# A change to a kernel

A Trainium2 kernel in raw Bass. Each change is traced through the code before it is run; then its result is given, and at the end why.

## The inputs

From the reference program:

~~~python
kernel_name = 'mk_adj_resnorm_d4_adj_r2_917f06'
~~~

The reference program's inputs, by name, type and shape:

~~~text
x: float32 [2048, 64]
adj: float32 [2048, 2048]
L0_gnn_W: float32 [128, 64]
L0_gnn_b: float32 [64]
L1_gnn_t: float32 [1]
L1_gnn_B: float32 [64, 64]
L1_gnn_W1: float32 [65, 128]
L1_gnn_b1: float32 [128]
L1_gnn_W2: float32 [128, 64]
L1_gnn_b2: float32 [64]
L2_gnn_weight: float32 [64, 64]
L2_gnn_bias: float32 [64]
L3_gnn_kernel: float32 [64, 64]
L3_gnn_bias: float32 [64]
~~~

## The kernel

This version passes the check below. Parts that the changes do not touch are left out, as marked.

~~~python
from contextlib import ExitStack
import numpy as np
import concourse.bass as bass
from concourse import mybir
ALU = mybir.AluOpType
ACT = mybir.ActivationFunctionType
AX_X = mybir.AxisListType.X
F32 = mybir.dt.float32
F16 = mybir.dt.float16
BF16 = mybir.dt.bfloat16
I32 = mybir.dt.int32
I16 = mybir.dt.int16
U16 = mybir.dt.uint16
RMAX = bass.bass_isa.ReduceOp.max
P = 128
QD = 32
NQ = P // QD
CW = 512
NEIGHBOURS = 100
LN_EPS = 1e-5
CENTRED = ("b1", "W2", "BT", "WL2", "b2", "b3", "K")
WCOLS = {"WA": 64, "b0": 64, "WB": 64, "W1": 128, **{name: 64 for name in CENTRED}, "I": 64,
         "w1t": 1, "h_bias": 1, "t": 1}
NBLOCKS = 16
CCOLS = {"ident": P, "paired": P, "own": QD, "base": NBLOCKS * QD, "spread": P, "count": NQ * QD, "each": 1}
def column_ranges(widths):
    at, out = 0, {}
    for name, w in widths.items():
        out[name] = (at, at + w)
        at += w
    return out, at
def gnn_kernel(nc, x, adj, wpack, cpack, out):
    N, D = x.shape
    NB = N // P
    NE = N // CW
    NR = NB // NE
    QROWS = N // NQ
    SLOTS = 4
    ALL_SLOTS = 2 * SLOTS
    WR, WTOT = column_ranges(WCOLS)
    CR, CTOT = column_ranges(CCOLS)
    PART_SCALE = [None, 4096.0, 4096.0, 16384.0]
    SUM_SCALE = [None, 1 / 4096.0, 2.0 ** (127 - NEIGHBOURS) / 4096.0, 1 / 16384.0]
    with ExitStack() as ctx:
        def sb(name, shape, dt):
            return ctx.enter_context(nc.sbuf_tensor(name, shape, dt))
        def psum(name, shape, dt):
            return ctx.enter_context(nc.psum_tensor(name, shape, dt))
        def sem(name):
            return ctx.enter_context(nc.semaphore(name))
        stage = sb("stage", [P, SLOTS, NQ, QROWS], F32)
        AT = sb("AT", [P, NB, NE, CW], BF16)
        WT = sb("WT", [P, NE, NB, CW], I16)
        XP = sb("XP", [P, 2, NB, 2 * D], F16)
        X = sb("X", [P, NB, D], F32)
        Z = sb("Z", [P, NB, D], F32)
        XB = sb("XB", [P, NB, D], F32)
        weights = sb("weights", [P, WTOT], F32)
        cb = sb("cb", [P, CTOT], BF16)
        diag = sb("diag", [P, NB, P], F16)
        cnt = sb("cnt", [P, NR, NQ, QD], BF16)
        later = sb("later", [P, 2, CW], BF16)
        sum0 = sb("sum0", [P, 2, CW], F32)
        t = sb("t", [P, NB, D], F32)
        v = sb("v", [P, NB, D + 1], F32)
# ... lines 66 to 86 left out
        inv = sb("inv", [P, NB], F32)
        xs = sb("xs", [P, 8], F32)
        xt0 = diag[:].rearrange("p c n -> p (c n)").bitcast(F32).rearrange("p (k n) -> p k n", k=2)
        sumL, xtL, hid = stage[:, 0], stage[:, 2], stage[:, 3]
        ZP = Z[:].rearrange("p c f -> p (c f)").bitcast(F16).rearrange("p (c f) -> p c f", c=NB)
        psC = psum("psC", [P, NQ, CW], F32)
        psS = psum("psS", [P, CW], F32)
        psN = psum("psN", [P, CW], F32)
        psX = psum("psX", [P, CW], F32)
        psH = psum("psH", [P, CW], F32)
# ... lines 97 to 99 left out
        weights_loaded = sem("weights_loaded")
        filled = [sem(f"filled{i}") for i in range(ALL_SLOTS)]
        transposed = sem("transposed")
        h_bias_ready = sem("h_bias_ready")
        xmax_ready = sem("xmax_ready")
        xmax_all = sem("xmax_all")
        scale_ready = sem("scale_ready")
        inverse_ready = sem("inverse_ready")
# ... lines 108 to 114 left out
        spread_taken = sem("spread_taken")
# ... lines 116 to 122 left out
        deg_taken = sem("deg_taken")
# ... lines 124 to 129 left out
        sum_taken = sem("sum_taken")
        xt_ready = sem("xt_ready")
        xt_taken = sem("xt_taken")
        hid_ready = sem("hid_ready")
        hid_taken = sem("hid_taken")
        z_ready = sem("z_ready")
        z_taken = sem("z_taken")
        dz_ready = sem("dz_ready")
        dense_ready = sem("dense_ready")
        dense_taken = sem("dense_taken")
# ... lines 140 to 159 left out
        def W(name, upto=None):
            return weights[:, WR[name][0]:WR[upto or name][1]]
        def C(name):
            return cb[:, CR[name][0]:CR[name][1]]
        def chunk(e, n=1):
            return slice(NR * e, NR * (e + n))
        def layer_chunk(l, e):
            return NE * l + e
        def parts_count(l, e):
            return 1 if l == 0 else 2 + layer_chunk(l - 1, e)
        def per_node(row):
            return row.unsqueeze(2).to_broadcast([P, row.shape[1], D])
        def per_feature(row, n=NR):
            return row.unsqueeze(1).to_broadcast([P, n, D])
        def natural(cols):
            return cols.rearrange("p (k b h) -> p k h b", b=QD, h=2)
        def sum_bank(l, e):
            if l == 0:
                return psS[:]
            return (psN[:], psS[:])[e % 2] if l == 1 else (psN[:], psC[:, 2], psC[:, 3], psS[:])[e]
        def z_bank(e):
            return (psN[:], psS[:])[e % 2]
        def deg_bank(e):
            return psH if e == 0 else psX
        def dense_bank(l, e):
            if l == 0:
                return psH[:]
            return (psH[:], psH[:], psX[:], psH[:])[e] if l == 1 else (psH[:], psX[:], psC[:, 0], psC[:, 1])[e]
        def turn_bank(e):
            return psC[:, e % 2]
        PAIRS = NQ // 2
        STEPS = NE * NR
        def slot_of(m):
            return m if m < 8 else m - 8 if m < 12 else m - 6 if m < 14 else m - 14
        def fills_before(m):
            return sum(slot_of(k) == slot_of(m) for k in range(m))
        def slot(s):
            if s < SLOTS:
                return stage[:, s]
            flat = WT[:, s // 2].rearrange("p k n -> p (k n)").bitcast(F32)
            return flat[:, (s % 2) * N:(s % 2 + 1) * N].rearrange("p (Q j) -> p Q j", Q=NQ)
# ... lines 201 to 203 left out
        def store(queue, h, q):
            cs = chunk(2 * h, 2)
            queue.dma_start(od[q][:, cs], X[QD * q:QD * (q + 1), cs]).then_inc(stored, 16)
# ... lines 207 to 209 left out
            def load_lower(m):
                if m >= ALL_SLOTS:
                    sp.wait_ge(transposed, m - 8 + 1 if m < 12 else m - 6 + 1)
                for q in range(NQ // 2):
                    sp.dma_start(slot(slot_of(m))[QD * q:QD * (q + 1)], ad[m, q]
                                 ).then_inc(filled[slot_of(m)], 16)
# ... lines 216 to 234 left out
        def _(pool):
            steps = [0]
            def step(ins):
                steps[0] += 1
                ins.then_inc(pool_step, 1)
                pool.wait_ge(pool_step, steps[0])
            def square_relu(e):
                pool.wait_ge(y_ready, e + 1)
                ye = v[:, chunk(e), 0:D]
                nc.gpsimd.tensor_tensor(X[:, chunk(e)], ye, ye, ALU.mult).then_inc(ysq_ready, 1)
            def centre_relu(e):
                pool.wait_ge(ymean_ready, e + 1)
                ye = v[:, chunk(e), 0:D]
                step(nc.gpsimd.tensor_tensor(ye, ye, per_node(ymean[:, chunk(e)]), ALU.add))
            def combine(e):
                te = t[:, chunk(e)]
                pool.wait_ge(ssroot_ready, e + 1)
                step(nc.gpsimd.tensor_tensor(te, v[:, chunk(e), 0:D], per_node(ssroot[:, chunk(e)]), ALU.mult))
                step(nc.gpsimd.tensor_tensor(te, te, XB[:, chunk(e)], ALU.add))
                nc.gpsimd.tensor_tensor(X[:, chunk(e)], te, te, ALU.mult).then_inc(tsq_ready, 1)
            def scale_rows(e):
                pool.wait_ge(root_ready, e + 1)
                nc.gpsimd.tensor_tensor(X[:, chunk(e)], t[:, chunk(e)], per_node(root[:, e, 0]), ALU.mult
                                        ).then_inc(x_ready, 1)
            def add_bias(e):
                pool.wait_ge(z_taken, e + 1)
                nc.gpsimd.tensor_tensor(Z[:, chunk(e)], Z[:, chunk(e)], per_feature(W("b0")), ALU.add
                                        ).then_inc(z_biased, 1)
            def weigh(e):
                pool.wait_ge(deg_taken, e + 1)
                pool.wait_ge(z_biased, e + 1)
                nc.gpsimd.tensor_tensor(Z[:, chunk(e)], Z[:, chunk(e)], per_node(degp[:, chunk(e)]),
                                        ALU.mult).then_inc(dz_ready, 1)
            def l2_root(e):
                pool.wait_ge(ss_ready, e + 1)
                nc.gpsimd.tensor_tensor(ssroot[:, chunk(e)], ss[:, chunk(e)], power[:, 0, 0:NR],
                                        ALU.pow).then_inc(ssroot_ready, 1)
            def var_root(l, e):
                pool.wait_ge(var_ready, layer_chunk(l, e) + 1)
                n = 2 if l == 2 else 1
                nc.gpsimd.tensor_tensor(root[:, e, 0:n], var[:, e, 0:n], power[:, 0:n, 0:NR],
                                        ALU.pow).then_inc(root_ready, 1)
            def diagonals(e):
                pool.wait_ge(deg_taken, e + 1)
                nc.gpsimd.tensor_tensor(diag[:, chunk(e)], C("paired").unsqueeze(1).to_broadcast([P, NR, P]),
                                        ndeg[:, chunk(e)].unsqueeze(2).to_broadcast([P, NR, P]), ALU.mult
                                        ).then_inc(diag_ready, 1)
            def residual(l, e):
                pool.wait_ge(x_ready, layer_chunk(l - 1, e) + 1)
                if l == 1 and e == 0:
                    pool.wait_ge(centred, 1)
                nc.gpsimd.tensor_tensor(XB[:, chunk(e)], X[:, chunk(e)], per_feature(W(f"b{l}")),
                                        ALU.add).then_inc(xb_ready, 1)
            def norm_root(h):
                pool.wait_ge(n2_ready, h + 1)
                cs = chunk(2 * h, 2)
                nc.gpsimd.tensor_tensor(nroot[:, cs], n2[:, cs], power[:, 1, 0:2 * NR], ALU.pow
                                        ).then_inc(nroot_ready, 1)
            nc.gpsimd.memset(power[:, 0], -0.5)
            nc.gpsimd.memset(v[:, :, D:D + 1], LN_EPS)
            nc.gpsimd.memset(power[:, 1], 0.5).then_inc(power_ready, 1)
            pool.wait_ge(power_ready, 1)
            pool.wait_ge(xmax_ready, 1)
            nc.gpsimd.partition_all_reduce(xs[:, 1:2], xs[:, 0:1], P, RMAX).then_inc(xmax_all, 1)
            pool.wait_ge(xmean_ready, 1)
            nc.gpsimd.tensor_tensor(XB[:], X[:], per_node(xmean[:]), ALU.add).then_inc(xc_ready, 1)
            pool.wait_ge(own_weights_loaded, 16)
            add_bias(0)
            weigh(0)
            for e in range(1, NE):
                add_bias(e)
            pool.wait_ge(xc_ready, 1)
            pool.wait_ge(consts_loaded, 16)
            for e in range(NE - 2):
                square_relu(e)
                centre_relu(e)
                l2_root(e)
                combine(e)
                var_root(0, e)
                scale_rows(e)
                weigh(e + 1)
                diagonals(e)
                residual(1, e)
            diagonals(2)
# ... lines 319 to 323 left out
            var_root(0, 3)
            pool.wait_ge(parts_ready, parts_count(1, 3))
            residual(1, 2)
            residual(1, 3)
# ... lines 328 to 339 left out
        def _(act):
            def load_upper(m):
                if m >= ALL_SLOTS:
                    act.wait_ge(transposed, m - 8 + 1 if m < 12 else m - 6 + 1)
                for q in range(NQ // 2, NQ):
                    act.dma_start(slot(slot_of(m))[QD * q:QD * (q + 1)], ad[m, q]
                                  ).then_inc(filled[slot_of(m)], 16)
            def split_high():
                act.wait_ge(inverse_ready, 1)
                nc.scalar.activation(XP[:, 0, :, 0:D], X[:], ACT.Copy, scale=xs[:, 4:5]).then_inc(high_ready, 1)
            def take_z(e):
                act.wait_ge(z_ready, e + 1)
                nc.scalar.activation(Z[:, chunk(e)], z_bank(e)[:, 0:NR * D].rearrange("p (r f) -> p r f", r=NR),
                                     ACT.Copy).then_inc(z_taken, 1)
            def take_xt(l, e):
                act.wait_ge(xt_ready, NE * l + e + 1)
                if l == 0 and e == 0:
                    act.wait_ge(scale_ready, 1)
                if l == 0 and e >= 2:
                    act.wait_ge(z_ready, e - 1)
                to = xt0[:, e % 2] if l == 0 else xtL[:, e]
                scale = xs[:, 3:4] if l == 0 else SUM_SCALE[1]
                nc.scalar.activation(to, psX[:], ACT.Copy, scale=scale).then_inc(xt_taken, 1)
            def take_counts(e):
                act.wait_ge(counts_ready, e + 1)
                nc.scalar.activation(cnt[:].rearrange("p r (k h) b -> p (r k) h b", h=2), natural(psH[:]),
                                     ACT.Copy).then_inc(counts_taken, 1)
            def take_spread(e):
                act.wait_ge(spread_ready, e + 1)
                nc.scalar.activation(natural(later[:, e % 2]), psH[:].rearrange("p (k h b) -> p k h b", h=2, b=QD),
                                     ACT.Copy).then_inc(spread_taken, 1)
            def take_sum(l, e):
                i = layer_chunk(l, e)
                act.wait_ge(sum_ready, i + 1)
                if l == 0 and e >= 2:
                    act.wait_ge(dense_ready, i - 1)
                to = sum0[:, e % 2] if l == 0 else sumL[:, e]
                scale = xs[:, 3:4] if l == 0 else SUM_SCALE[l]
                nc.scalar.activation(to.rearrange("p (k h b) -> p k h b", h=2, b=QD), natural(sum_bank(l, e)),
                                     ACT.Copy, scale=scale).then_inc(sum_taken, 1)
            def take_chain(i, h):
                act.wait_ge(chain_ready, PAIRS * i + h + 1)
                e, m = i // NR, i % NR
                tiles = slice(NQ * m + PAIRS * h, NQ * m + PAIRS * (h + 1))
                nc.scalar.activation(WT[:, e, tiles], psC[:, PAIRS * h:PAIRS * (h + 1)], ACT.Relu
                                     ).then_inc(chain_taken, 1)
            def take_step(i):
                for h in range(PAIRS):
                    take_chain(i, h)
            def take_turned(e):
                act.wait_ge(turned, e + 1)
                nc.scalar.activation(XP[:, 0, chunk(e)], turn_bank(e).rearrange("p (Q f) -> p Q f", Q=NQ),
                                     ACT.Copy).then_inc(turned_taken, 1)
            def take_hidden(e):
                act.wait_ge(hid_ready, e + 1)
                if e == 0:
                    act.wait_ge(h_bias_ready, 1)
                nc.scalar.activation(hid[:, e], psX[:], ACT.Tanh, bias=W("h_bias")).then_inc(hid_taken, 1)
            def squares(l, e):
                act.wait_ge(dense_taken, layer_chunk(l, e) + 1)
                nc.scalar.activation(v[:, chunk(e), 0:D], t[:, chunk(e)], ACT.Square, scale=0.125
                                     ).then_inc(square_ready, 1)
            def norm_tanh(e):
                act.wait_ge(norm_ready, e + 1)
                nc.scalar.activation(tanh[:, chunk(e)], norm[:, chunk(e)], ACT.Tanh).then_inc(tanh_ready, 1)
            def norm_squares(e):
                act.wait_ge(dense_ready, layer_chunk(3, e) + 1)
                rows = dense_bank(3, e).rearrange("p (r f) -> p r f", r=NR)[:, :, D:2 * D]
                nc.scalar.activation(v[:, chunk(e), 0:D], rows, ACT.Square).then_inc(sq_ready, 1)
# ... lines 409 to 415 left out
            def take_logs(h):
                act.wait_ge(atanh_in, h + 1)
                cs = chunk(2 * h, 2)
                nc.scalar.activation(logs[:, 0, cs], norm[:, cs], ACT.Ln, bias=1.0, scale=1.0)
                nc.scalar.activation(logs[:, 1, cs], norm[:, cs], ACT.Ln, bias=1.0, scale=-1.0).then_inc(ln_ready, 1)
            load_upper(0)
            for q in range(NQ // 2, NQ):
# ... lines 423 to 428 left out
            take_xt(0, 0)
            load_upper(6)
            load_upper(7)
            take_counts(0)
            take_xt(0, 1)
            load_upper(8)
            take_spread(0)
            take_sum(0, 0)
            take_z(0)
            take_step(0)
            load_upper(9)
            take_xt(0, 2)
            take_z(1)
            load_upper(10)
            take_step(1)
            take_xt(0, 3)
            load_upper(11)
            take_z(2)
            take_z(3)
            take_counts(1)
            load_upper(12)
            take_step(2)
            load_upper(13)
            take_spread(1)
            take_step(3)
            load_upper(14)
            take_sum(0, 1)
            take_step(4)
            load_upper(15)
            take_step(5)
            take_counts(2)
            take_step(6)
            take_spread(2)
            take_step(7)
            take_sum(0, 2)
            take_step(8)
            take_xt(1, 0)
            take_step(9)
            take_hidden(0)
            take_counts(3)
            take_sum(0, 3)
            take_spread(3)
            take_step(10)
            take_xt(1, 1)
            take_step(11)
            take_hidden(1)
            take_step(12)
            take_xt(1, 2)
            take_step(13)
            take_hidden(2)
            take_step(14)
            take_sum(1, 0)
            take_xt(1, 3)
            take_sum(1, 1)
            take_hidden(3)
            take_step(15)
            squares(1, 0)
            take_sum(1, 2)
            squares(1, 1)
# ... lines 488 to 528 left out
        def _(dve):
            steps = [0]
            def step(ins):
                steps[0] += 1
                ins.then_inc(dve_step, 1)
                dve.wait_ge(dve_step, steps[0])
            def transposes(m):
                e, r = m // NR, m % NR
                dve.wait_ge(filled[slot_of(m)], 16 * NQ * (fills_before(m) + 1))
                halves = slot(slot_of(m)).rearrange("p Q j -> p (Q j)").bitcast(BF16).rearrange(
                    "p (k h c a w) -> p k h c a w", k=2, h=2, a=QD, w=2)
                to = AT[:, :, e, P * r:P * (r + 1)].rearrange("p c (k b h) -> p k c b h", k=2, h=2)
                nc.vector.transpose(to[:, :, :, :, 0], halves[:, :, 0, :, :, 1])
                nc.vector.transpose(to[:, :, :, :, 1], halves[:, :, 1, :, :, 1]).then_inc(transposed, 1)
            def split(l, e, rows, scale):
                parts = ZP[:, chunk(e)] if l == 2 else XP[:, l % 2, chunk(e)]
                step(nc.vector.tensor_scalar(parts[:, :, 0:D], rows, scale, None, ALU.mult))
                nc.vector.scalar_tensor_tensor(parts[:, :, D:2 * D], rows, scale, parts[:, :, 0:D],
                                               ALU.mult, ALU.subtract).then_inc(parts_ready, 1)
            def take_degrees(e):
                cs = chunk(e)
                dve.wait_ge(deg_ready, e + 1)
                step(nc.vector.tensor_scalar(degp[:, cs], deg_bank(e)[:, cs], 1.0, 1.0, ALU.add, ALU.max))
                step(nc.vector.scalar_tensor_tensor(floor[:, cs], degp[:, cs], 1e-24, degp[:, cs], ALU.mult, ALU.mult))
                nc.vector.tensor_scalar(ndeg[:, cs], deg_bank(e)[:, cs], -1.0, None, ALU.mult).then_inc(deg_taken, 1)
            def add_own_part(e):
                rows = dense_bank(0, e)[:, 0:NR * D].rearrange("p (r f) -> p r f", r=NR)
                dve.wait_ge(dz_ready, e + 1)
                dve.wait_ge(dense_ready, e + 1)
                nc.vector.tensor_tensor(t[:, chunk(e)], rows, Z[:, chunk(e)], ALU.add).then_inc(dense_taken, 1)
            def relu0(e):
                dve.wait_ge(dense_taken, e + 1)
                nc.vector.tensor_scalar(v[:, chunk(e), 0:D], t[:, chunk(e)], 0.0, None, ALU.max).then_inc(y_ready, 1)
            def sums0(e):
                cs = chunk(e)
                dve.wait_ge(y_ready, e + 1)
                step(nc.vector.tensor_reduce(ymean[:, cs], v[:, cs, 0:D], AX_X, ALU.add))
                nc.vector.tensor_scalar(ymean[:, cs], ymean[:, cs], -1.0 / D, None, ALU.mult).then_inc(ymean_ready, 1)
                dve.wait_ge(ysq_ready, e + 1)
                step(nc.vector.tensor_reduce(ss[:, cs], X[:, cs], AX_X, ALU.add))
                nc.vector.tensor_tensor(ss[:, cs], ss[:, cs], floor[:, cs], ALU.max).then_inc(ss_ready, 1)
            def variance0(e):
                dve.wait_ge(tsq_ready, e + 1)
                step(nc.vector.tensor_reduce(var[:, e, 1], X[:, chunk(e)], AX_X, ALU.add))
                nc.vector.tensor_scalar(var[:, e, 0], var[:, e, 1], 1.0 / D, LN_EPS, ALU.mult, ALU.add
                                        ).then_inc(var_ready, 1)
            def split1(e):
                dve.wait_ge(x_ready, e + 1)
                split(1, e, X[:, chunk(e)], PART_SCALE[1])
            def centre(first, last):
                k = CENTRED.index(last) - CENTRED.index(first) + 1
                rows = W(first, last).rearrange("p (k f) -> p k f", f=D)
                step(nc.vector.tensor_reduce(wmean[:, 0:k], rows, AX_X, ALU.add))
                nc.vector.scalar_tensor_tensor(rows, wmean[:, 0:k].unsqueeze(2).to_broadcast([P, k, D]), -1.0 / D,
                                               rows, ALU.mult, ALU.add).then_inc(centred, 1)
            def activate0(e):
                ye = v[:, chunk(e), 0:D]
                dve.wait_ge(dense_taken, e + 1)
                step(nc.vector.tensor_scalar(ye, t[:, chunk(e)], 0.0, None, ALU.max))
                step(nc.vector.tensor_tensor(u[:], ye, ye, ALU.mult))
                step(nc.vector.tensor_reduce(ss[:, chunk(e)], u[:], AX_X, ALU.add))
                nc.vector.tensor_tensor(ss[:, chunk(e)], ss[:, chunk(e)], floor[:, chunk(e)], ALU.max
                                        ).then_inc(ss_ready, 1)
                step(nc.vector.tensor_reduce(ymean[:, chunk(e)], ye, AX_X, ALU.add))
                step(nc.vector.scalar_tensor_tensor(ye, per_node(ymean[:, chunk(e)]), -1.0 / D, ye, ALU.mult, ALU.add))
# ... lines 594 to 618 left out
            def add_residual(l, e):
                i = layer_chunk(l, e)
                rows = dense_bank(l, e)[:, 0:NR * D].rearrange("p (r f) -> p r f", r=NR)
                dve.wait_ge(xb_ready, i - NE + 1)
                dve.wait_ge(dense_ready, i + 1)
                nc.vector.tensor_tensor(t[:, chunk(e)], rows, XB[:, chunk(e)], ALU.add).then_inc(dense_taken, 1)
# ... lines 625 to 633 left out
            def exp_map(e):
                cs = chunk(e)
                dve.wait_ge(tanh_ready, e + 1)
                step(nc.vector.tensor_tensor(gain[:, cs], gain[:, cs], tanh[:, cs], ALU.mult))
                step(nc.vector.tensor_tensor(u[:], t[:, cs], per_node(gain[:, cs]), ALU.mult))
                split(3, e, u[:], PART_SCALE[3])
# ... lines 640 to 668 left out
            def add_projected(e):
                dve.wait_ge(projected, e + 1)
                if e == 0:
                    dve.wait_ge(xb_ready, 3 * NE)
                nc.vector.tensor_tensor(t[:, chunk(e)], t[:, chunk(e)], XB[:, chunk(e)], ALU.add
                                        ).then_inc(dense_taken, 1)
# ... lines 675 to 682 left out
            step(nc.vector.tensor_scalar(xs[:, 2:3], xs[:, 2:3], 2.0 ** -100, 2.0 ** 100, ALU.max, ALU.min))
            nc.vector.tensor_scalar(xs[:, 3:4], xs[:, 2:3], 2.0 ** -14, None, ALU.mult).then_inc(scale_ready, 1)
            dve.wait_ge(scale_ready, 1)
            nc.vector.reciprocal(xs[:, 4:5], xs[:, 3:4]).then_inc(inverse_ready, 1)
            step(nc.vector.tensor_reduce(xmean[:], X[:], AX_X, ALU.add))
            nc.vector.tensor_scalar(xmean[:], xmean[:], -1.0 / D, None, ALU.mult).then_inc(xmean_ready, 1)
            dve.wait_ge(high_ready, 1)
            dve.wait_ge(inverse_ready, 1)
            nc.vector.scalar_tensor_tensor(XP[:, 0, :, D:2 * D], X[:], xs[:, 4:5], XP[:, 0, :, 0:D],
                                           ALU.mult, ALU.subtract).then_inc(parts_ready, 1)
            transposes(2)
            transposes(3)
            transposes(4)
            take_degrees(0)
            transposes(5)
            dve.wait_ge(weights_loaded, 16)
            nc.vector.scalar_tensor_tensor(W("h_bias"), W("w1t"), W("t"), W("h_bias"), ALU.mult, ALU.add
                                           ).then_inc(h_bias_ready, 1)
# ... lines 701 to 704 left out
            transposes(7)
            sums0(0)
            transposes(8)
            transposes(9)
            variance0(0)
            transposes(10)
            split1(0)
            take_degrees(1)
            add_own_part(1)
            relu0(1)
            transposes(11)
            sums0(1)
            transposes(12)
            transposes(13)
            take_degrees(2)
            variance0(1)
            transposes(14)
            split1(1)
            add_own_part(2)
            transposes(15)
            activate0(2)
            centre("W2", "K")
# ... lines 727 to 775 left out
        def _(pe):
            def sum_block(l, e, c):
                if c % NR == 0 and l == 2:
                    pe.wait_ge(turned_taken, c // NR + 1)
                if c % NR == 0 and l != 2:
                    pe.wait_ge(parts_ready, parts_count(l, c // NR))
                if c == 0:
                    if l == 0 and e >= 1:
                        pe.wait_ge(sum_taken, e)
                        pe.wait_ge(z_taken, NE)
                    if l == 1:
                        if e == 0:
                            pe.wait_ge(z_taken, NE)
                        else:
                            pe.wait_ge(sum_taken, NE + e - 1)
                    if l == 2 and (e == 0 or e == NE - 1):
                        pe.wait_ge(sum_taken, 2 * NE)
                    if l == 2:
                        pe.wait_ge(chain_taken, PAIRS * NR * (e + 1))
                    if l == 3:
                        pe.wait_ge(sum_taken, layer_chunk(l - 1, e) + 1)
                matrix = WT[:, e, c].bitcast(BF16) if l == 2 else AT[:, c, e]
                last = c == NB - 1 and l >= 2
                ins = nc.tensor.matmul(sum_bank(l, e), XP[:, l % 2, c], matrix, start=(c == 0), stop=last)
                if last:
                    ins.then_inc(sum_ready, 1)
            def sums(l, e, groups):
                for c in range(NR * groups.start, NR * groups.stop):
                    sum_block(l, e, c)
            def add_own(l, e):
                if l == 1:
                    pe.wait_ge(diag_ready, e + 1)
                for r in range(NR):
                    c = NR * e + r
                    ins = nc.tensor.matmul(sum_bank(l, e)[:, P * r:P * (r + 1)], XP[:, l % 2, c],
                                           diag[:, c] if l == 1 else C("paired"), start=False, stop=(r == NR - 1))
                ins.then_inc(sum_ready, 1)
            def transpose_x(l, e):
                j = NE * l + e
                if j >= 1:
                    pe.wait_ge(xt_taken, j)
                if l == 1 and e >= 1:
                    pe.wait_ge(hid_taken, e)
                if l == 1 and e < 2:
                    pe.wait_ge(deg_taken, NE - 1 + e)
                pe.wait_ge(parts_ready, parts_count(l, e))
                for r in range(NR):
                    ins = nc.tensor.matmul(psX[:, P * r:P * (r + 1)], XP[:, l % 2, NR * e + r], C("ident"),
                                           start=True, stop=True)
                ins.then_inc(xt_ready, 1)
            def own_part(e):
                pe.wait_ge(xt_taken, e + 1)
                if e % 2 == 1:
                    pe.wait_ge(sum_taken, 1)
                if e >= 2:
                    pe.wait_ge(z_taken, e - 1)
                if e == 0:
                    pe.wait_ge(own_weights_loaded, 16)
                for r in range(NR):
                    ins = nc.tensor.matmul(z_bank(e)[:, D * r:D * (r + 1)], xt0[:, e % 2, P * r:P * (r + 1)], W("WA"),
                                           start=True, stop=True)
                ins.then_inc(z_ready, 1)
            def counts(e, cols=slice(0, CW)):
                if e >= 1:
                    pe.wait_ge(dense_taken, e)
                for k in range(NR):
                    one = C("count")[:, QD * k:QD * (k + 1)]
                    for g in range(NQ):
                        ins = nc.tensor.matmul(psH[QD * g:QD * (g + 1), cols], one, AT[:, NQ * g + k, e, cols],
                                               start=(k == 0), stop=(k == NR - 1))
                if cols.stop == CW:
                    ins.then_inc(counts_ready, 1)
            def sum_cols(e, first, last, between=None):
                cols = slice(P * first, P * last)
                for c in range(NB):
                    nc.tensor.matmul(psS[:, cols], XP[:, 0, c], AT[:, c, e, cols], start=(c == 0), stop=False)
                    if between is not None and c == NB // 2 - 1:
                        between()
                for r in range(first, last):
                    ins = nc.tensor.matmul(psS[:, P * r:P * (r + 1)], XP[:, 0, NR * e + r], C("paired"), start=False,
                                           stop=(r == last - 1))
                if last == NR:
                    ins.then_inc(sum_ready, 1)
            def spread(e):
                pe.wait_ge(counts_taken, e + 1)
                nc.tensor.matmul(psH[:], C("spread"), cnt[:].rearrange("p r Q b -> p (r Q b)"), start=True, stop=True
                                 ).then_inc(spread_ready, 1)
            def degrees(e):
                pe.wait_ge(spread_taken, 1) if e == 0 else pe.wait_ge(counts_taken, e + 1)
                if e >= 2:
                    pe.wait_ge(deg_taken, e)
                if e == NE - 1:
                    pe.wait_ge(hid_taken, 1)
                for r in range(NR):
                    c = NR * e + r
                    ins = nc.tensor.matmul(deg_bank(e)[:, c:c + 1], cnt[:, r].rearrange("p Q b -> p (Q b)"),
                                           C("each"), start=True, stop=True)
                ins.then_inc(deg_ready, 1)
            def chain(i):
                e, m = i // NR, i % NR
                if m == 0:
                    pe.wait_ge(spread_taken, e + 1)
                for h in range(PAIRS):
                    if i >= 1:
                        pe.wait_ge(chain_taken, PAIRS * (i - 1) + h + 1)
                    for q in range(PAIRS * h, PAIRS * (h + 1)):
                        rows = slice(QD * q, QD * (q + 1))
                        for g in range(NQ):
                            c = NQ * m + g
                            nc.tensor.matmul(psC[QD * g:QD * (g + 1), q], C("base")[rows, QD * c:QD * (c + 1)],
                                             later[rows, e % 2], start=True, stop=False)
                    for q in range(PAIRS * h, PAIRS * (h + 1)):
                        rows = slice(QD * q, QD * (q + 1))
                        for g in range(NQ):
                            ins = nc.tensor.matmul(psC[QD * g:QD * (g + 1), q], C("own")[rows],
                                                   AT[rows, NQ * m + g, e], start=False, stop=True)
                    ins.then_inc(chain_ready, 1)
            def turn(e):
                pe.wait_ge(parts_ready, parts_count(2, e))
# ... lines 895 to 897 left out
                for q in range(NQ):
                    for g in range(NQ):
                        ins = nc.tensor.matmul(turn_bank(e)[QD * g:QD * (g + 1), P * q:P * (q + 1)],
                                               C("ident")[:, QD * q:QD * (q + 1)], ZP[:, NQ * e + g],
                                               start=True, stop=True)
                ins.then_inc(turned, 1)
            def hidden(e):
                pe.wait_ge(xt_taken, NE + e + 1)
                if e == 0:
                    pe.wait_ge(weights_loaded, 16)
                nc.tensor.matmul(psX[:], W("W1"), xtL[:, e], start=True, stop=True).then_inc(hid_ready, 1)
            def dense(l, e):
                i = layer_chunk(l, e)
                bank = dense_bank(l, e)
                pe.wait_ge(sum_taken, i + 1)
                if l == 0:
                    pe.wait_ge(spread_taken, e + 1)
                    if e == 0:
                        pe.wait_ge(deg_taken, 1)
                        pe.wait_ge(weights_loaded, 16)
                if l == 1:
                    pe.wait_ge(hid_taken, e + 1)
                    if e == 0:
                        pe.wait_ge(centred, 2)
                        pe.wait_ge(dense_taken, NE)
                    if e == 1 or e == 3:
                        pe.wait_ge(dense_taken, NE + e // 2 + 1)
                    if e == 2:
                        pe.wait_ge(hid_taken, NE)
                if l == 2:
                    pe.wait_ge(dense_taken, 2 * NE)
                if l == 3:
                    pe.wait_ge(dense_taken, i - NE + 1)
                for r in range(NR):
                    cols = slice(P * r, P * (r + 1))
                    to = bank[:, D * r:D * (r + 1)]
                    if l == 0:
                        ins = nc.tensor.matmul(to, sum0[:, e % 2, cols], W("WB"), start=True, stop=True)
                    if l == 1:
                        nc.tensor.matmul(to, hid[:, e, cols], W("W2"), start=True, stop=False)
                        ins = nc.tensor.matmul(to, sumL[:, e, cols], W("BT"), start=False, stop=True)
                    if l == 2:
                        ins = nc.tensor.matmul(to, sumL[:, e, cols], W("WL2"), start=True, stop=True)
                    if l == 3:
                        ins = nc.tensor.matmul(bank[:, 2 * D * r:2 * D * (r + 1)], sumL[:, e, cols], W("K", "I"),
                                               start=True, stop=True)
                ins.then_inc(dense_ready, 1)
            every = range(NE)
            late = range(NE - 1, NE)
            first = slice(0, 2 * P)
            second = slice(2 * P, CW)
            most = slice(0, 3 * P)
            rest = slice(3 * P, CW)
            def spread_first():
                spread(0)
            pe.wait_ge(consts_loaded, 16)
            pe.wait_ge(transposed, 2)
            counts(0, first)
            transpose_x(0, 0)
            sum_cols(0, 0, 2)
            pe.wait_ge(transposed, 4)
            counts(0, second)
            transpose_x(0, 1)
            sum_cols(0, 2, 4, spread_first)
            own_part(0)
            degrees(0)
            chain(0)
            transpose_x(0, 2)
            own_part(1)
            dense(0, 0)
            chain(1)
            transpose_x(0, 3)
            own_part(2)
            own_part(3)
            for e in range(1, NE - 1):
                pe.wait_ge(transposed, NR * (e + 1))
                counts(e)
                for c in range(NB):
                    sum_block(0, e, c)
                    if c == 1:
                        chain(NR * e - 2)
                    if c == 5:
                        spread(e)
                        degrees(e)
                    if c == 11:
                        chain(NR * e - 1)
                add_own(0, e)
                chain(NR * e)
                dense(0, e)
                if e == 1:
                    chain(NR * e + 1)
                    sums(1, 0, range(0, 1))
                if e == 2:
                    transpose_x(1, 0)
                    chain(NR * e + 1)
                    hidden(0)
            e = NE - 1
            pe.wait_ge(transposed, NB - 1)
            counts(e, most)
            pe.wait_ge(sum_taken, e)
            sum_cols(e, 0, 3)
            pe.wait_ge(transposed, NB)
            counts(e, rest)
            sum_cols(e, 3, 4)
            degrees(e)
            spread(e)
            sums(1, 0, range(1, 2))
            chain(10)
            dense(0, e)
            transpose_x(1, 1)
            hidden(1)
            chain(11)
            sums(1, 1, range(0, 2))
            chain(12)
            transpose_x(1, 2)
            sums(1, 0, range(2, 3))
            chain(13)
            hidden(2)
            sums(1, 1, range(2, 3))
            chain(14)
            sums(1, 0, late)
            add_own(1, 0)
            transpose_x(1, 3)
            sums(1, 1, late)
            add_own(1, 1)
            hidden(3)
            dense(1, 0)
            chain(15)
            sums(1, 2, every)
            add_own(1, 2)
            dense(1, 1)
# ... lines 1029 to 1061 left out
    def twice(w):
        return np.concatenate([w, w], axis=0)
    def on_all(v):
        return np.broadcast_to(v.reshape(1, -1), (P, v.size))
# ... lines 1066 to 1086 left out
    spread = fine & (((m < NBLOCKS) & (block == m) & (quarter == q)) | ((m == NBLOCKS) & (quarter > q)))
# ... lines 1088 to 1093 left out
def kernel(**inputs):
# ... lines 1095 to 1102 left out
    args = [nc.dram_tensor(name, a.shape, mybir.dt.from_np(a.dtype), kind="ExternalInput").ap()
            for name, a in arrays.items()]
    out = nc.dram_tensor("out", arrays["x"].shape, F32, kind="ExternalOutput").ap()
# ... lines 1106 to 1109 left out
~~~

## The check

Each version is built for the chip and then run in the instruction-level simulator with its race detector on. The run must end, and the outputs must be finite and agree with the reference within bounds. A version can fail by a data race, a semaphore race, a deadlock, NaN or inf, wrong values, a read of memory that it has not written, or a refusal by the build. The simulator fills memory that was never written with NaN and refuses most reads of bytes that still belong to an earlier tile. The race detector takes semaphore waits and drains, with what follows from them, as order. Queue order serves between TensorE's matmuls and transposes, except in the row-tile case below; on another engine it does not order a compute instruction's write after an earlier compute instruction's read, whatever the distance. It also counts as data races, when nothing orders them, two engines on one PSUM bank and 32-partition quadrant, reads included; two matmuls from different row tiles of one tiling mode into one bank and quadrant; and two Pool instructions in which different Q7 cores both read or both write the same 16 partitions, the cores being counted from each operand's start partition. A wait on an engine's compute instruction covers its earlier compute instructions. Most reads of SBUF or PSUM bytes last written under another tensor's name are refused, padding included.

## Change 1, to the kernel above

~~~diff
--- before.py
+++ after.py
@@ -59,6 +59,7 @@
         cb = sb("cb", [P, CTOT], BF16)
         diag = sb("diag", [P, NB, P], F16)
         cnt = sb("cnt", [P, NR, NQ, QD], BF16)
+        W1P = sb("W1P", [P, 3, P], BF16)
         later = sb("later", [P, 2, CW], BF16)
         sum0 = sb("sum0", [P, 2, CW], F32)
         t = sb("t", [P, NB, D], F32)
@@ -87,7 +88,8 @@
         inv = sb("inv", [P, NB], F32)
         xs = sb("xs", [P, 8], F32)
         xt0 = diag[:].rearrange("p c n -> p (c n)").bitcast(F32).rearrange("p (k n) -> p k n", k=2)
-        sumL, xtL, hid = stage[:, 0], stage[:, 2], stage[:, 3]
+        sumL, hid = stage[:, 0], stage[:, 3]
+        xtL = stage[:, 2].rearrange("p Q j -> p (Q j)").bitcast(F16).rearrange("p (k n) -> p k n", n=CW)
         ZP = Z[:].rearrange("p c f -> p (c f)").bitcast(F16).rearrange("p (c f) -> p c f", c=NB)
         psC = psum("psC", [P, NQ, CW], F32)
         psS = psum("psS", [P, CW], F32)
@@ -101,6 +103,7 @@
         filled = [sem(f"filled{i}") for i in range(ALL_SLOTS)]
         transposed = sem("transposed")
         h_bias_ready = sem("h_bias_ready")
+        w1_step = sem("w1_step")
         xmax_ready = sem("xmax_ready")
         xmax_all = sem("xmax_all")
         scale_ready = sem("scale_ready")
@@ -178,12 +181,12 @@
                 return psS[:]
             return (psN[:], psS[:])[e % 2] if l == 1 else (psN[:], psC[:, 2], psC[:, 3], psS[:])[e]
         def z_bank(e):
-            return (psN[:], psS[:])[e % 2]
+            return psN[:]
         def deg_bank(e):
             return psH if e == 0 else psX
         def dense_bank(l, e):
             if l == 0:
-                return psH[:]
+                return (psN[:], psN[:], psH[:], psH[:])[e]
             return (psH[:], psH[:], psX[:], psH[:])[e] if l == 1 else (psH[:], psX[:], psC[:, 0], psC[:, 1])[e]
         def turn_bank(e):
             return psC[:, e % 2]
@@ -298,6 +301,13 @@
             nc.gpsimd.partition_all_reduce(xs[:, 1:2], xs[:, 0:1], P, RMAX).then_inc(xmax_all, 1)
             pool.wait_ge(xmean_ready, 1)
             nc.gpsimd.tensor_tensor(XB[:], X[:], per_node(xmean[:]), ALU.add).then_inc(xc_ready, 1)
+            pool.wait_ge(weights_loaded, 16)
+            for k in range(3):
+                nc.gpsimd.tensor_copy(W1P[:, k], W("W1")).then_inc(w1_step, 1)
+                pool.wait_ge(w1_step, 2 * k + 1)
+                if k < 2:
+                    nc.gpsimd.tensor_tensor(W("W1"), W("W1"), W1P[:, k], ALU.subtract).then_inc(w1_step, 1)
+                    pool.wait_ge(w1_step, 2 * k + 2)
             pool.wait_ge(own_weights_loaded, 16)
             add_bias(0)
             weigh(0)
@@ -310,9 +320,9 @@
                 centre_relu(e)
                 l2_root(e)
                 combine(e)
+                weigh(e + 1)
                 var_root(0, e)
                 scale_rows(e)
-                weigh(e + 1)
                 diagonals(e)
                 residual(1, e)
             diagonals(2)
@@ -358,7 +368,7 @@
                 if l == 0 and e >= 2:
                     act.wait_ge(z_ready, e - 1)
                 to = xt0[:, e % 2] if l == 0 else xtL[:, e]
-                scale = xs[:, 3:4] if l == 0 else SUM_SCALE[1]
+                scale = xs[:, 3:4] if l == 0 else 1.0
                 nc.scalar.activation(to, psX[:], ACT.Copy, scale=scale).then_inc(xt_taken, 1)
             def take_counts(e):
                 act.wait_ge(counts_ready, e + 1)
@@ -394,7 +404,8 @@
                 act.wait_ge(hid_ready, e + 1)
                 if e == 0:
                     act.wait_ge(h_bias_ready, 1)
-                nc.scalar.activation(hid[:, e], psX[:], ACT.Tanh, bias=W("h_bias")).then_inc(hid_taken, 1)
+                nc.scalar.activation(hid[:, e], psX[:], ACT.Tanh, bias=W("h_bias"), scale=SUM_SCALE[1]
+                                     ).then_inc(hid_taken, 1)
             def squares(l, e):
                 act.wait_ge(dense_taken, layer_chunk(l, e) + 1)
                 nc.scalar.activation(v[:, chunk(e), 0:D], t[:, chunk(e)], ACT.Square, scale=0.125
@@ -429,59 +440,59 @@
             take_xt(0, 0)
             load_upper(6)
             load_upper(7)
+            take_xt(0, 1)
+            take_z(0)
+            take_xt(0, 2)
+            load_upper(8)
+            take_z(1)
             take_counts(0)
-            take_xt(0, 1)
-            load_upper(8)
+            take_xt(0, 3)
+            take_z(2)
+            load_upper(9)
             take_spread(0)
             take_sum(0, 0)
-            take_z(0)
+            take_z(3)
+            load_upper(10)
             take_step(0)
-            load_upper(9)
-            take_xt(0, 2)
-            take_z(1)
-            load_upper(10)
+            load_upper(11)
             take_step(1)
-            take_xt(0, 3)
-            load_upper(11)
-            take_z(2)
-            take_z(3)
+            take_step(2)
+            load_upper(12)
             take_counts(1)
-            load_upper(12)
-            take_step(2)
             load_upper(13)
             take_spread(1)
+            take_sum(0, 1)
+            load_upper(14)
             take_step(3)
-            load_upper(14)
-            take_sum(0, 1)
             take_step(4)
             load_upper(15)
             take_step(5)
+            take_xt(1, 0)
             take_counts(2)
             take_step(6)
             take_spread(2)
+            take_sum(0, 2)
             take_step(7)
-            take_sum(0, 2)
+            take_hidden(0)
             take_step(8)
-            take_xt(1, 0)
+            take_xt(1, 1)
             take_step(9)
-            take_hidden(0)
+            take_hidden(1)
+            take_step(10)
             take_counts(3)
             take_sum(0, 3)
             take_spread(3)
-            take_step(10)
-            take_xt(1, 1)
             take_step(11)
-            take_hidden(1)
             take_step(12)
             take_xt(1, 2)
             take_step(13)
             take_hidden(2)
             take_step(14)
+            take_step(15)
             take_sum(1, 0)
             take_xt(1, 3)
             take_sum(1, 1)
             take_hidden(3)
-            take_step(15)
             squares(1, 0)
             take_sum(1, 2)
             squares(1, 1)
@@ -693,8 +704,8 @@
             transposes(2)
             transposes(3)
             transposes(4)
+            transposes(5)
             take_degrees(0)
-            transposes(5)
             dve.wait_ge(weights_loaded, 16)
             nc.vector.scalar_tensor_tensor(W("h_bias"), W("w1t"), W("t"), W("h_bias"), ALU.mult, ALU.add
                                            ).then_inc(h_bias_ready, 1)
@@ -705,22 +716,22 @@
             transposes(7)
             sums0(0)
             transposes(8)
+            take_degrees(1)
             transposes(9)
+            add_own_part(1)
+            relu0(1)
             variance0(0)
             transposes(10)
             split1(0)
-            take_degrees(1)
-            add_own_part(1)
-            relu0(1)
+            sums0(1)
             transposes(11)
-            sums0(1)
             transposes(12)
-            transposes(13)
             take_degrees(2)
             variance0(1)
+            transposes(13)
+            add_own_part(2)
+            split1(1)
             transposes(14)
-            split1(1)
-            add_own_part(2)
             transposes(15)
             activate0(2)
             centre("W2", "K")
@@ -780,12 +791,9 @@
                 if c % NR == 0 and l != 2:
                     pe.wait_ge(parts_ready, parts_count(l, c // NR))
                 if c == 0:
-                    if l == 0 and e >= 1:
-                        pe.wait_ge(sum_taken, e)
-                        pe.wait_ge(z_taken, NE)
                     if l == 1:
                         if e == 0:
-                            pe.wait_ge(z_taken, NE)
+                            pe.wait_ge(dense_taken, 2)
                         else:
                             pe.wait_ge(sum_taken, NE + e - 1)
                     if l == 2 and (e == 0 or e == NE - 1):
@@ -816,8 +824,8 @@
                     pe.wait_ge(xt_taken, j)
                 if l == 1 and e >= 1:
                     pe.wait_ge(hid_taken, e)
-                if l == 1 and e < 2:
-                    pe.wait_ge(deg_taken, NE - 1 + e)
+                if l == 1 and e != 1:
+                    pe.wait_ge(deg_taken, min(2 + e, NE))
                 pe.wait_ge(parts_ready, parts_count(l, e))
                 for r in range(NR):
                     ins = nc.tensor.matmul(psX[:, P * r:P * (r + 1)], XP[:, l % 2, NR * e + r], C("ident"),
@@ -825,10 +833,8 @@
                 ins.then_inc(xt_ready, 1)
             def own_part(e):
                 pe.wait_ge(xt_taken, e + 1)
-                if e % 2 == 1:
-                    pe.wait_ge(sum_taken, 1)
-                if e >= 2:
-                    pe.wait_ge(z_taken, e - 1)
+                if e >= 1:
+                    pe.wait_ge(z_taken, e)
                 if e == 0:
                     pe.wait_ge(own_weights_loaded, 16)
                 for r in range(NR):
@@ -836,8 +842,12 @@
                                            start=True, stop=True)
                 ins.then_inc(z_ready, 1)
             def counts(e, cols=slice(0, CW)):
-                if e >= 1:
-                    pe.wait_ge(dense_taken, e)
+                if e == 1:
+                    pe.wait_ge(deg_taken, 1)
+                if e == 2:
+                    pe.wait_ge(spread_taken, 2)
+                if e == NE - 1:
+                    pe.wait_ge(dense_taken, NE - 1)
                 for k in range(NR):
                     one = C("count")[:, QD * k:QD * (k + 1)]
                     for g in range(NQ):
@@ -864,8 +874,10 @@
                 pe.wait_ge(spread_taken, 1) if e == 0 else pe.wait_ge(counts_taken, e + 1)
                 if e >= 2:
                     pe.wait_ge(deg_taken, e)
+                if e == 2:
+                    pe.wait_ge(xt_taken, NE + 1)
                 if e == NE - 1:
-                    pe.wait_ge(hid_taken, 1)
+                    pe.wait_ge(hid_taken, 2)
                 for r in range(NR):
                     c = NR * e + r
                     ins = nc.tensor.matmul(deg_bank(e)[:, c:c + 1], cnt[:, r].rearrange("p Q b -> p (Q b)"),
@@ -904,8 +916,11 @@
             def hidden(e):
                 pe.wait_ge(xt_taken, NE + e + 1)
                 if e == 0:
-                    pe.wait_ge(weights_loaded, 16)
-                nc.tensor.matmul(psX[:], W("W1"), xtL[:, e], start=True, stop=True).then_inc(hid_ready, 1)
+                    pe.wait_ge(w1_step, 5)
+                    pe.wait_ge(deg_taken, 3)
+                for k in range(3):
+                    ins = nc.tensor.matmul(psX[:], W1P[:, k], xtL[:, e], start=(k == 0), stop=(k == 2))
+                ins.then_inc(hid_ready, 1)
             def dense(l, e):
                 i = layer_chunk(l, e)
                 bank = dense_bank(l, e)
@@ -913,8 +928,10 @@
                 if l == 0:
                     pe.wait_ge(spread_taken, e + 1)
                     if e == 0:
-                        pe.wait_ge(deg_taken, 1)
+                        pe.wait_ge(z_taken, NE)
                         pe.wait_ge(weights_loaded, 16)
+                    if e == 1:
+                        pe.wait_ge(dense_taken, 1)
                 if l == 1:
                     pe.wait_ge(hid_taken, e + 1)
                     if e == 0:
@@ -948,65 +965,69 @@
             second = slice(2 * P, CW)
             most = slice(0, 3 * P)
             rest = slice(3 * P, CW)
-            def spread_first():
-                spread(0)
             pe.wait_ge(consts_loaded, 16)
             pe.wait_ge(transposed, 2)
             counts(0, first)
             transpose_x(0, 0)
-            sum_cols(0, 0, 2)
+            sum_cols(0, 0, 2, lambda: transpose_x(0, 1))
+            own_part(0)
+            transpose_x(0, 2)
+            own_part(1)
             pe.wait_ge(transposed, 4)
             counts(0, second)
-            transpose_x(0, 1)
-            sum_cols(0, 2, 4, spread_first)
-            own_part(0)
+            transpose_x(0, 3)
+            own_part(2)
+            sum_cols(0, 2, 4, lambda: spread(0))
+            own_part(3)
             degrees(0)
             chain(0)
-            transpose_x(0, 2)
-            own_part(1)
             dense(0, 0)
             chain(1)
-            transpose_x(0, 3)
-            own_part(2)
-            own_part(3)
-            for e in range(1, NE - 1):
-                pe.wait_ge(transposed, NR * (e + 1))
-                counts(e)
-                for c in range(NB):
-                    sum_block(0, e, c)
-                    if c == 1:
-                        chain(NR * e - 2)
-                    if c == 5:
-                        spread(e)
-                        degrees(e)
-                    if c == 11:
-                        chain(NR * e - 1)
-                add_own(0, e)
-                chain(NR * e)
-                dense(0, e)
-                if e == 1:
-                    chain(NR * e + 1)
-                    sums(1, 0, range(0, 1))
-                if e == 2:
-                    transpose_x(1, 0)
-                    chain(NR * e + 1)
-                    hidden(0)
+            pe.wait_ge(transposed, 6)
+            counts(1, first)
+            pe.wait_ge(sum_taken, 1)
+            sum_cols(1, 0, 2)
+            chain(2)
+            pe.wait_ge(transposed, 8)
+            counts(1, second)
+            sum_cols(1, 2, 4, lambda: spread(1))
+            degrees(1)
+            chain(3)
+            dense(0, 1)
+            chain(4)
+            pe.wait_ge(transposed, 10)
+            counts(2, first)
+            pe.wait_ge(sum_taken, 2)
+            sum_cols(2, 0, 2)
+            chain(5)
+            transpose_x(1, 0)
+            pe.wait_ge(transposed, 12)
+            counts(2, second)
+            chain(6)
+            sum_cols(2, 2, 4, lambda: spread(2))
+            degrees(2)
+            chain(7)
+            dense(0, 2)
+            sums(1, 0, range(0, 1))
+            hidden(0)
+            chain(8)
+            transpose_x(1, 1)
+            chain(9)
+            hidden(1)
             e = NE - 1
             pe.wait_ge(transposed, NB - 1)
             counts(e, most)
             pe.wait_ge(sum_taken, e)
             sum_cols(e, 0, 3)
+            sums(1, 0, range(1, 2))
+            chain(10)
             pe.wait_ge(transposed, NB)
             counts(e, rest)
             sum_cols(e, 3, 4)
             degrees(e)
             spread(e)
-            sums(1, 0, range(1, 2))
-            chain(10)
+            chain(11)
             dense(0, e)
-            transpose_x(1, 1)
-            hidden(1)
-            chain(11)
             sums(1, 1, range(0, 2))
             chain(12)
             transpose_x(1, 2)
@@ -1015,6 +1036,7 @@
             hidden(2)
             sums(1, 1, range(2, 3))
             chain(14)
+            chain(15)
             sums(1, 0, late)
             add_own(1, 0)
             transpose_x(1, 3)
@@ -1022,7 +1044,6 @@
             add_own(1, 1)
             hidden(3)
             dense(1, 0)
-            chain(15)
             sums(1, 2, every)
             add_own(1, 2)
             dense(1, 1)
~~~

### Trace

1. The diff, in order.
- W1P [P,3,128] BF16 is a new SBUF tensor.
- xtL becomes an F16 view of stage[:,2], and w1_step is a new semaphore.
- z_bank is always psN. dense_bank(0,·) becomes psN, psN, psH, psH.
- Pool splits W1 into three BF16 parts. weigh(e+1) moves ahead of var_root.
- take_xt for l=1 uses scale 1.0, and the factor 1/4096 moves to take_hidden.
- The ACT and DVE lists are reordered.
- PE waits change in sum_block, transpose_x, own_part, counts, degrees, hidden and dense. The PE list is rewritten with sum_cols halves, and chain(15) moves earlier.

2. Is there space? W1P adds 768 bytes.
- stage 32768, AT and WT 65536 each, XP 8192, X+Z+XB 12288, weights 835*4=3340, cb 1057*2=2114, diag 4096, cnt 1024, later 2048, sum0 4096, t 4096 and v 4160 come to 209294.
- The unprinted tensors whose use is visible (u 1024, about twelve rows of 64, var, root, logs, power, wmean) are about 2270. inv and xs add 96.
- With 768 the sum is near 212430, against about 208 KiB. About three tensors of lines 66-86 cannot be named. The sum is tight but shows no overflow.

3. W1P arithmetic and handshake. Copy k=0 gives w1_step 1 and is waited on; the subtract gives 2, waited; then 3, 4, 5. PE waits `w1_step, 5` before reading.
- Each residual W1 -= part is exact in fp32, and three 8-bit parts hold 24 bits.
- W1 lies outside the CENTRED names, so `centre` does not touch it. The only printed matmul reader of W1 was hidden, now on W1P.
- All Pool operands are SBUF and start at partition 0.

4. Could `pool.wait_ge(weights_loaded, 16)` hang? The load's issue is unprinted. DVE waits for the same semaphore before the omitted lines holding transposes(6), so the load cannot depend on transposes past 5. Those need nothing from Pool after xmean. This closes.

5. Does F16 xtL lose value? XP holds F16 high and low parts, and the identity matmul reproduces each one exactly in psX. The copy at 1.0 back to F16 is therefore exact. The layer-normed maximum is about 7.94*4096=32.5k, below 65504, if no affine exceeds it; XP itself already holds that range. tanh(in/4096 + h_bias) equals the old expression. stage[:,2] gives 8 rows of 512 F16, and e<=3. The BF16 stationary and F16 moving mix already appears with XP and AT.

6. Who last used the stage slots? Slot 2 last held m=10. take_xt(1,0) follows transpose_x(1,0), which waits parts_ready 2 from split1(0), issued after transposes(10). Slot 3 held m=11, and hidden(0) comes after `transposed, 12`. Slot 0 held m=14, and take_sum(1,0) follows `transposed, NB`. All are ordered.

7. psN by hand. own_part(e) waits z_taken e, so each z is drained before the next. dense(0,0) waits z_taken 4, dense(0,1) waits dense_taken 1, and sums(1,0) c=0 waits dense_taken 2. sums(1,2) waits sum_taken 5, covering sum(1,0). No pair is open.

8. psH. counts(0), spread(0) (counts_taken 1), degrees(0) (spread_taken 1), counts(1) (deg_taken 1), spread(1) (counts_taken 2), counts(2) (spread_taken 2), spread(2), dense(0,2) (spread_taken 3), counts(3) (dense_taken 3), spread(3), dense(0,3) (spread_taken 4), dense(1,0) (dense_taken 4). Every reader is waited for.

9. psX. transpose_x(0,0..3) each wait the previous xt_taken. degrees(1) comes after own_part(3), which waited xt_taken 4.
- transpose_x(1,0) waits deg_taken 2, degrees(2) waits xt_taken 5, and hidden(0) waits deg_taken 3.
- transpose_x(1,1) has no deg wait, but hidden(0) and hid_taken 1 precede it. hidden(1) waits xt_taken 6.
- degrees(3) waits hid_taken 2, and transpose_x(1,2) waits deg_taken 4 and hid_taken 2. transpose_x(1,3) waits hid_taken 3.

10. psS. Each e>=1 has `sum_taken, e` before sum_cols, and z no longer lives there. Does the second half's start=True harm the first? The Trainium skill's PSUM page says first_mm clears bits, not data, and the first half's group is already closed with its paired matmuls. AT columns are covered: 6, 8, 10, 12, 15, 16 transposes are awaited. sums(1,1) waits sum_taken 4.

11. SBUF reuse. take_xt(0,2) waits z_ready 1 and take_xt(0,3) z_ready 2, which guards xt0. diagonals(0) overwrites xt0 after add_bias(3), hence after z_taken 4. take_sum(0,2) waits dense_ready 1. later[0] is rewritten by take_spread(2) after chain(3), and later[1] by take_spread(3) after chain(7). cnt is rewritten only after counts_ready, past its PE readers. WT[:,3] (slots 6 and 7, m=12 and 13) is written from chain(12), after transposed 16.

12. Deadlock, first stretch. PE: T(0,0), T(0,1), own0, T(0,2), own1, counts0, T(0,3), own2, spread0, sum0, own3. ACT: xt0, xt1, z0, xt2, z1, counts0, xt3, z2, spread0, sum0, z3. Each ACT entry needs only a PE entry already reachable; own3 needs z2, taken before spread0. load_upper(8..11) need transposed 1..4.

13. Middle stretch. ACT step2 precedes counts1, and PE chain(2) precedes counts(1,second). load_upper(14) needs transposed 9, and transposes(8) needs sums0(0).
- PE transpose_x(1,0) needs split1(0), whose add_own_part(1) needs dense(0,1), already issued, and weigh(1), now before var_root and needing deg_taken 2. take_degrees(1) precedes it on DVE.
- PE `transposed, 12` needs sums0(1), hence Pool's square_relu(1), after residual(1,0). That waits centred 1; the matching centre is unprinted, earlier on DVE.

14. Second trip. Pool weigh(2) waits deg_taken 3 before var_root(0,1). On DVE, take_degrees(2) stands before variance0(1), and PE degrees(2) needs xt_taken 5, served by ACT after step5. transpose_x(1,1) needs split1(1), after add_own_part(2), and dense(0,2) precedes on PE. No cycle.

15. Last trip. ACT: step10, counts3, sum3, spread3, step11, step12, xt(1,2), step13, hidden2, step14, step15, sum(1,0). PE emits chain10, counts3, sum3, degrees3, spread3, chain11, dense(0,3), chain12, T(1,2), chain13, hidden2, chain14, chain15, sums late: the same order. take_degrees(3) is unprinted. transpose_x(1,2) needs it and parts_ready 4, both fed by PE entries already issued.

16. Weighing. No fault was found in values, banks or waits; space and the unprinted DVE tail are the residue. The riskiest access is psX shared by degrees(2) and hidden(0), closed by `pe.wait_ge(deg_taken, 3)`. The forecast is that the version passes.

Verdict before the run: it passes the check (chance of passing: 83 in 100).

### Result

The version passed the check. It also gave the right result on a Trainium2 chip.

## Why change 1 passed

A near version deadlocked:

~~~text
DeadlockException: Deadlock detected!
simulate(): machine quiescent with 34 timeline(s) still parked — deadlock:
  core 0 I-2011: parked on SemWait { wait: SyncWait { sync_type: semaphore, id: 134, ant_name: Some("deg_taken"), wait_mode: sem_ge_imm, wait_value: Some(5), wait_reg: None }, receive_overhead_ns: 12 }
  core 0 I-210: parked on SemWait { wait: SyncWait { sync_type: semaphore, id: 154, ant_name: Some("var_ready"), wait_mode: sem_ge_imm, wait_value: Some(5), wait_reg: None }, receive_overhead_ns: 35 }
[cut]
~~~

From that version to this one:

~~~diff
--- before.py
+++ after.py
@@ -826,5 +826,5 @@
                     pe.wait_ge(hid_taken, e)
                 if l == 1 and e != 1:
-                    pe.wait_ge(deg_taken, 2 + e)
+                    pe.wait_ge(deg_taken, min(2 + e, NE))
                 pe.wait_ge(parts_ready, parts_count(l, e))
                 for r in range(NR):
~~~

The place where this could most easily have broken is a count. Each `take_degrees` adds one to `deg_taken` and is written for one of NE chunks, with NE = 4 (`CW = 512`, 16 blocks of 128 rows). The highest value is therefore 4.

`pe.wait_ge(deg_taken, min(2 + e, NE))` asks for 2 at e = 0, 4 at e = 2 and 4 at e = 3. e = 1 is skipped, because `hidden(0)` has already waited for 3 on the same in-order queue.

The near version's `2 + e` asks for 5 at e = 3. The message shows that wait parked: `deg_taken`, `wait_value: Some(5)`. PE then stops at `transpose_x(1, 3)`, ahead of `dense(1, 0)`. The second timeline, parked on `var_ready` at 5, is likely `var_root(1, 0)`, which waits for `layer_chunk(1, 0) + 1` = 5 and so for work behind `dense(1, 0)`. Its call is among the left-out lines.

The deciding rule is from the code: a wait value must not exceed the total of the increments. The message confirms it. At e = 3 the capped wait asks nothing beyond what `transpose_x(1, 2)` already had.

The trace in hindsight. The forecast was right. The order checks in steps 12 to 15 carry it, and step 15 ties the `deg_taken` wait of `transpose_x(1,2)` to `take_degrees(3)`. The wait at the last index was never compared with the total of increments. Step 9 lists for the last transpose only "transpose_x(1,3) waits hid_taken 3" and passes over its `deg_taken` wait of 4, the very line on which the near version hangs. The reasons are thus partial.

On recount the 209294 bytes, the slot map and the semaphore values agree with the printed code. One sentence of step 5 is false: with XP and AT the stationary operand is the F16 `XP` and the moving one the BF16 `AT`, the reverse of `hidden`. The mix of a BF16 stationary and an F16 moving operand does already appear, but in `turn`, with `C("ident")` and `ZP`.

Steps 2, 4, 13 and 15 rested in part on left-out lines: unnamed tensors, the weight load and transposes(6), the first `centre`, and `take_degrees(3)`. The pass settles those doubts about space and the DVE tail for the simulator. The separate chip run gave the right result.

To carry over. When a wait value is computed from a loop index, as when waits of `transpose_x` on `deg_taken` are rewritten, evaluate it at the last index and compare it with the total number of increments that the semaphore ever receives.
